# A change to a kernel

A Trainium2 kernel in raw Bass. Each change is traced through the code before it is run; then its result is given, and at the end why.

## The inputs

The reference program's inputs, by name, type and shape:

~~~text
x: float32 [8, 256, 512]
cond_2048: float32 [8, 512]
L0_cond_Wq: float32 [256, 256]
L0_cond_Wk: float32 [256, 256]
L0_cond_Wv: float32 [256, 256]
L0_cond_b: float32 [1]
L0_ffn_gate_W_packed: int32 [4096, 256]
L0_ffn_gate_scales: float32 [4096, 16]
L0_ffn_up_W_packed: int32 [4096, 256]
L0_ffn_up_scales: float32 [4096, 16]
L0_ffn_down_W_packed: int32 [512, 2048]
L0_ffn_down_scales: float32 [512, 128]
~~~

## The kernel

This version passes the check below. Parts that the changes do not touch are left out, as marked.

~~~python
from contextlib import ExitStack
import concourse.bass as bass
import numpy as np
from concourse import mybir
P = 128
B, C, T = 8, 256, 512
F = 4096
NHEAD, DH = 16, 16
CK = C // P
TT = T // P
BLOCK = 32
QUADS = NHEAD // 4
UNIT_HEADS = P // DH
HALF = 64
SLOTS = NHEAD // 2
SEED_ROW = 48
MAX_ROW = 51
STACK_ROWS = 53
SEED_Q = 1024.0
MASK_K = 32768.0
MAX_K = 16.0
SCORE_SCALE = DH ** -0.5
Y_SCALE = 64.0
W_SCALE = 64.0
I_SCALE = 64.0
CODE_SCALE = 2.0 ** 6
UNITS = F // P
GROUP = 4
CHUNKS = B * C // 512
STEPS = CHUNKS * UNITS
RING = 2 * GROUP
IN_RING = GROUP + 1
AHEAD_UNITS = 3
# ... lines 34 to 39 stand in the diff
STACK_DMAS = 10
MAX_DMAS = 2
def build(nc, x, mask, bias, wq, wk, wv, packed, scales, out):
    f32, f16, f8, u32 = mybir.dt.float32, mybir.dt.float16, mybir.dt.float8e4, mybir.dt.uint32
    ALU, ACT, AX = mybir.AluOpType, mybir.ActivationFunctionType, mybir.AxisListType
    ctx = ExitStack()
    with ctx:
        def sb(name, shape, dt):
            return ctx.enter_context(nc.sbuf_tensor(name, shape, dt))
        def ps(name, shape, dt):
            return ctx.enter_context(nc.psum_tensor(name, shape, dt))
        def sem(name):
            return ctx.enter_context(nc.semaphore(name))
# ... lines 53 to 73 stand in the diff
        v_half = wide[:, 2 * stack:2 * stack + 2 * v_words].rearrange(
            "p (u n c d) -> p u n c d", u=2, n=TT * UNIT_HEADS, c=2)
        parts = wide[:, 2 * stack + 2 * v_words:].rearrange("p (u n q) -> p u n q", u=2, q=T)
        qk = [[[parts[:, u, 2 * s + i, :] for i in range(2)] for u in range(2)] for s in range(2)]
        small = sb("small", [P, 2560], f32)
        x_in = small[:, 0:1024].rearrange("p (k t) -> p k t", k=CK)
        w_parts = [[small[:, 1024 + i * 512:1024 + (i + 1) * 512].bitcast(f16).rearrange(
            "p (e k o) -> p e k o", e=2, k=CK)[:, e] for e in range(2)] for i in range(3)]
        gelu = sb("gelu", [P, 2, T], f32)
        inter = sb("inter", [P, T], f32)
        av_sb = sb("av_sb", [P, T], f32)
        y_f = sb("y_f", [P, TT, 64], f32)
        y_rec = sb("y_rec", [P, TT, 4], f32)
        maxima = sb("maxima", [P, 2, 16], f32)
        max_rows = [sb("max_hi", [16, P], f16), sb("max_lo", [16, P], f16)]
        ident = sb("ident", [P, P], f32)
        any_key = sb("any_key", [P, B], f32)
        act_warm = sb("act_warm", [1, 1], f32)
# ... lines 92 to 98 stand in the diff
        mask_s = big[0:B, 4608:5120]
        any_b = big[0:B, 5120:5121]
        bias_b = big[0:B, 5121:5122]
        bias_s = big[0:B, 5122:5123]
        bias_hi = big[0:B, 5124:5125].bitcast(f16)[:, 0:1]
        bias_lo = big[0:B, 5125:5126]
        seed = big[0:B, 5632:5632 + 768].bitcast(f16).rearrange("b (r t) -> b r t", r=3)
        any_dram = nc.dram_tensor("any_keys", [B, 1], f32, kind="Internal").ap()
        seed_dram = nc.dram_tensor("seed_rows", [B, 3, T], f16, kind="Internal").ap()
# ... lines 108 to 117 stand in the diff
            return psum[:, 2 + r % 2 if j < LAST_SHARED else 4 + r, :]
        proj_in = [sem(f"proj_in{i}") for i in range(3)]
# ... lines 120 to 132 left out
        x_hi_s = sem("x_hi_s")
# ... lines 134 to 154 left out
        score_mm = sem("score_mm")
# ... lines 156 to 161 left out
        y_hi_s = sem("y_hi_s")
        y_lo_s = sem("y_lo_s")
        dq_in = [sem("dq_in0"), sem("dq_in1")]
        dq_step = sem("dq_step")
        w_f_s = sem("w_f_s")
        w_hi_s = sem("w_hi_s")
        w_lo_s = sem("w_lo_s")
# ... lines 169 to 174 stand in the diff
        inter_s = sem("inter_s")
        in_hi_s = sem("in_hi_s")
        in_lo_s = sem("in_lo_s")
        sum_mm = sem("sum_mm")
# ... lines 179 to 181 left out
        pool_spare = nc.gpsimd.alloc_register("pool_spare")
        block = ctx.enter_context(nc.Block())
# ... lines 184 to 205 left out
        def plan(g, first, last, shared):
            tile = AHEAD + sum(steps.split().count("m") for steps in PLAN[:g])
            for step in (SHARED_PLAN if shared else PLAN)[g].split():
# ... lines 209 to 218 left out
                if step == "m":
                    quad, at = 1 + tile // 16, tile % 16
# ... lines 221 to 242 left out
        def ffn(c):
            for u in range(UNITS * c, UNITS * (c + 1)):
                for step in ("G0", "G1", "G2", "G3", "U0", "U1", "U2", "U3"):
                    yield u, step, None
                if u >= GROUP and u % GROUP == 0:
# ... lines 248 to 259 stand in the diff
            for n, (b, g, step, _) in enumerate(steps):
                if step == "YN" and g == 0 and b >= SOLO and b % 2 == 0:
                    places = [m for m in range(n, len(steps)) if steps[m][2] == "|"]
                    ready.append(places[1] + 1)
# ... lines 264 to 269 stand in the diff
                for b, g, step, arg in span:
                    yield "attention", b, g, step, arg
# ... lines 272 to 279 left out
        def wait_from(eng, sem, value):
            if not isinstance(value, int) or value > 0:
                eng.wait_ge(sem, value)
        def wait_apart(eng, spare, sem, value):
            eng.wait_ge(sem, value)
            eng.reg_mov(spare, 0)
# ... lines 286 to 293 left out
        def load_x(sp, b):
            sp.dma_start(x_in, x[b].rearrange("(k p) t -> p k t", p=P)).then_inc(x_loaded, 16)
        def load_unit(sp, n):
            wait_from(sp, w_f_s, n - 1)
            sp.dma_start(dq_nibbles[:, n % 2, 1], packed[n]).then_inc(dq_in[n % 2], 16)
            sp.dma_start(dq_scales[:, n % 2],
                         scales[n].unsqueeze(1).broadcast_to([8, 16, WORDS])).then_inc(dq_in[n % 2], 16)
        def spill_unit(sp, n):
            sp.wait_ge(w_lo_s, n + 1)
            sp.dma_start(w_dram[n], w_ring[:, n % RING]).then_inc(w_out[n % RING], 16)
        def reload_unit(sp, n):
# ... lines 305 to 311 stand in the diff
                sp.dma_start(out[(4 * c + r) * P:(4 * c + r + 1) * P, :], acc[:, r, :]).then_inc(stored, 16)
        def load_rows(sp, c):
            wait_from(sp, stored, 64 * c)
            sp.dma_start(acc[:, :, :], x.rearrange("b (k p) t -> p (b k) t", p=P)[:, 4 * c:4 * c + 4, :]).then_inc(acc_in, 16)
# ... lines 316 to 319 left out
        def fill_half(eng, b, side, u, e):
# ... lines 321 to 328 left out
            eng.dma_start(k_stack[r + SEED_ROW:r + SEED_ROW + 3, side, slots, :],
                          seed_dram[b].unsqueeze(1).broadcast_to([3, 4, T])).then_inc(stack_in[u], 16)
        def fill_stack(sp, b, side, u, again):
            sp.wait_ge(qk_out[u], 64 * b + 64)
            if again:
                sp.wait_ge(score_mm, 32 * (b - 2) + 16 * u + 16)
# ... lines 335 to 340 left out
                    "e h (t q) -> e (h t) q", q=P), max_rows[i][:, :]).then_inc(max_in, 16)
# ... lines 342 to 348 stand in the diff
            if n >= RING:
# ... lines 350 to 360 stand in the diff
            done, nibbles = DQ_STEPS * n, dq_nibbles[:, n % 2]
            if k == 0:
                dve.wait_ge(dq_in[n % 2], 32 * (n // 2) + 32)
                nc.vector.tensor_scalar(nibbles[:, 0], nibbles[:, 1], 4, None,
# ... lines 365 to 376 stand in the diff
            load_x(sp, 0)
# ... lines 378 to 400 left out
            load_rows(sp, 0)
            for kind, b, g, step, arg in schedule():
                if kind == "ffn":
                    u, c = b, b // UNITS
# ... lines 405 to 411 stand in the diff
                            spill_unit(sp, n)
                    elif step == "U0" and c and u % UNITS == 1:
# ... lines 414 to 419 stand in the diff
                        load_x(sp, b + 2)
# ... lines 421 to 424 left out
                elif step == "G1":
# ... lines 426 to 431 stand in the diff
        def _(pool):
# ... lines 433 to 437 left out
            nc.gpsimd.memset(v_rows[:, :, :, DH:DH + 1], 1.0 / Y_SCALE).then_inc(fixed, 1)
            pool.wait_ge(fixed, 4)
            nc.gpsimd.memset(ident[:, :], 0.0).then_inc(ident_in, 1)
# ... lines 441 to 460 stand in the diff
                pool.wait_ge(av_done, kk - 2)
                wait_apart(pool, pool_spare, exp_done, 2 * kk + i + 1)
                nc.gpsimd.tensor_copy(p_half[:, half_slot(b, g, k), 0, :, i], p_new[:, i]).then_inc(p_hi_s, 1)
            def clear_v(u):
                wait_apart(pool, pool_spare, av_done, 16 * (HALVED - 1) + 8 * u + 8)
                nc.gpsimd.memset(v_slice(u)[:, :, 0, DH:32], 0.0).then_inc(v_cleared, 1)
                wait_apart(pool, pool_spare, v_cleared, u + 1)
                nc.gpsimd.memset(v_slice(u)[:, :, 0, DH:DH + 1], 1.0 / Y_SCALE).then_inc(v_summed, 1)
            x_low(0)
            def inter_low(u):
                wait_apart(pool, pool_spare, in_hi_s, u + 1)
                nc.gpsimd.tensor_tensor(in_lo[:, u % IN_RING, :], inter[:, :], in_hi[:, u % IN_RING, :],
                                        ALU.subtract).then_inc(in_lo_s, 1)
            for kind, b, g, step, arg in schedule():
                if kind == "ffn":
                    u = b
                    if step == "G1" and u:
# ... lines 478 to 483 stand in the diff
                    x_low(b + 1)
# ... lines 485 to 491 left out
        def _(act):
            def qk_part(b, side, u, first, bank):
# ... lines 494 to 499 left out
                scale = (1.0 if first else 1.0 / W_SCALE) if side else any_now[:, :]
                nc.scalar.activation(qk[side][u][0], bank, ACT.Copy, scale=scale).then_inc(qk_hi, 1)
            def v_part(b, u, first, scale):
# ... lines 503 to 505 left out
                if b >= HALVED:
                    nc.scalar.activation(v_slice(u)[:, :, 0, 0:DH],
                                         p_misc.rearrange("p (n d) -> p n d", d=DH),
                                         ACT.Copy, scale=scale).then_inc(v_hi_s, 1)
                    return
                nc.scalar.activation(v_rows[:, u, :, 0:DH], p_misc.rearrange("p (n d) -> p n d", d=DH),
                                     ACT.Copy, scale=scale).then_inc(v_ready, 1)
# ... lines 513 to 519 stand in the diff
                if not (first and g == 0):
                    act.wait_ge(max_in, 16 * MAX_DMAS * q)
                nc.scalar.activation(max_rows[0][:, :], p_misc[0:16, 0:P], ACT.Copy,
                                     scale=-1.0 / MAX_K).then_inc(max_hi_s, 1)
            act.dma_start(mask_all, mask[0].partition_broadcast(P)).then_inc(mask_in, 16)
            act.dma_start(mask_b, mask).then_inc(seed_in, 16)
            act.dma_start(bias_b, bias.partition_broadcast(B)).then_inc(seed_in, 16)
            act.wait_ge(warm_in, 1)
            nc.scalar.copy(act_warm[:, :], act_warm[:, :]).then_inc(act_own, 1)
# ... lines 529 to 544 left out
            def copy_av(q):
                act.wait_ge(av_done, 4 * q + 4)
                wait_from(act, y_t, q)
                nc.scalar.copy(av_sb[:, :], p_av).then_inc(av_out, 1)
# ... lines 549 to 555 stand in the diff
                if u >= IN_RING:
                    act.wait_ge(sum_mm, 4 * ((u - IN_RING) // GROUP + 1))
                nc.scalar.copy(in_hi[:, u % IN_RING, :], inter[:, :]).then_inc(in_hi_s, 1)
            for kind, b, g, step, arg in schedule():
                if kind == "ffn":
                    u = b
                    if step == "G0" and u:
                        inter_high(u - 1)
                    elif step == "G1" and AHEAD_UNITS <= u + AHEAD_UNITS - 1 < UNITS:
# ... lines 565 to 570 stand in the diff
                    k, i = int(step[1]), int(step[2])
                    act.wait_ge(score_mm, 8 * q + 2 * k + i + 1)
                    wait_from(act, av_done, 4 * q - 3 + k)
                    bank = score_bank(b, i)
                    if b >= HALVED:
                        n = 8 * (q - 4 * HALVED) + 2 * k + i
                        wait_from(act, p_lo_s, n - 1)
                        nc.scalar.activation(p_new[:, i], psum[:, bank:bank + 2, :], ACT.Exp,
                                             scale=SCORE_SCALE).then_inc(exp_done, 1)
                        continue
                    nc.scalar.activation(p_exp[:, k, :, i], psum[:, bank:bank + 2, :], ACT.Exp,
                                         scale=SCORE_SCALE).then_inc(exp_done, 1)
# ... lines 583 to 600 left out
        def _(dve):
# ... lines 602 to 658 left out
            for i in range(3):
                dve.wait_ge(wp_hi_s, i + 1)
                nc.vector.scalar_tensor_tensor(out=w_parts[i][1], in0=w_proj[i], scalar=W_SCALE, in1=w_parts[i][0],
                                               op0=ALU.mult, op1=ALU.subtract).then_inc(wp_lo_s, 1)
# ... lines 663 to 668 left out
            nc.vector.tensor_scalar(any_key[:, :], any_key[:, :], 1.0 / W_SCALE, None, ALU.mult).then_inc(dve_own, 1)
            dve.wait_ge(dve_own, 9)
            def inter_part(u):
# ... lines 672 to 678 stand in the diff
                dve.wait_ge(sum_mm, 4 * j + r + 1)
                if j % (UNITS // GROUP) == 0:
                    dve.wait_ge(acc_in, 16 * (j // (UNITS // GROUP)) + 16)
                else:
# ... lines 683 to 688 stand in the diff
                dve.wait_ge(av_done, kk - 2)
                slot = p_half[:, half_slot(b, g, k), :, :, i]
                nc.vector.tensor_tensor(slot[:, 1], p_new[:, i], slot[:, 0], ALU.subtract).then_inc(p_lo_s, 1)
            def v_low(b, u):
                dve.wait_ge(v_hi_s, 2 * (b - HALVED) + u + 1)
                nc.vector.scalar_tensor_tensor(out=v_slice(u)[:, :, 1, 0:DH],
                                               in0=p_misc.rearrange("p (n d) -> p n d", d=DH),
                                               scalar=1.0 / W_SCALE, in1=v_slice(u)[:, :, 0, 0:DH],
                                               op0=ALU.mult, op1=ALU.subtract).then_inc(v_ready, 1)
            late = None
            for kind, b, g, step, arg in schedule():
                if kind == "attention" and (step[0] == "S" and b >= HALVED or (b, step) == (B, "A2")):
                    if late:
                        p_low(*late)
                    late = (b, g, int(step[1]), int(step[2])) if step[0] == "S" else None
                if kind == "ffn":
                    u, n = b, b + AHEAD_UNITS
                    if step[0] == "G" and step[1] in "012" and n < UNITS:
                        decode(dve, n, int(step[1]))
                    elif step == "G3" and AHEAD_UNITS <= n - 1 < UNITS:
# ... lines 709 to 716 stand in the diff
                elif step == "m":
                    if b < SOLO:
                        reduce_maximum(*of_batch(b, arg[0]), arg[1])
                    elif arg[1] % 2:
                        reduce_pair(*of_batch(b, arg[0]), arg[1] - 1, 4)
# ... lines 722 to 734 left out
        def _(pe):
            def first_qk(side, u, bank):
                for k in range(CK):
                    last = nc.tensor.matmul(bank, w_proj[side][:, k, u * P:(u + 1) * P], x_in[:, k, :],
# ... lines 739 to 809 left out
            def product_v(b, g, k):
# ... lines 811 to 818 left out
                for e in range(2):
                    for i in range(2):
                        r = 64 * e + 32 * i
                        last = nc.tensor.matmul(p_av[r:r + 32, :], v_rows[:, *v_at(g, e, i, k), :],
                                                p_exp[:, k, e, i, :], start=(k == 0), stop=(k == TT - 1))
                last.then_inc(av_done, 1)
            def transpose_y(q):
                pe.wait_ge(av_out, q + 1)
                for t in range(TT):
                    last = nc.tensor.transpose(p_av[:, t * P:(t + 1) * P], av_sb[:, t * P:(t + 1) * P], ident[:, :])
# ... lines 829 to 838 left out
            pe.wait_ge(v_ready, 1)
            pe.wait_ge(ident_in, 2)
# ... lines 841 to 857 stand in the diff
            def gate(u, k):
                if k == 0:
                    if u % UNITS == 0:
                        pe.wait_ge(y_lo_s, 8 * (u // UNITS) + 8)
                    if u < UNITS:
                        pe.wait_ge(w_lo_s, u + 1)
# ... lines 864 to 882 stand in the diff
                    elif j < LAST_SHARED:
                        if r < 2:
                            pe.wait_ge((gelu_s, inter_s)[r], GROUP * j + GROUP + 1)
                        else:
# ... lines 887 to 905 stand in the diff
                    misc = (max_lo_s, q + 1)
                elif step[0] == "S":
                    scores(b, side, g, int(step[1]), int(step[2]))
                elif step == "m":
                    nb, ng = of_batch(b, arg[0])
# ... lines 911 to 924 left out
                elif step[0:2] in WORK and step[2] in "ab":
# ... lines 926 to 936 left out
                    else:
                        part = "QK".index(step[0])
                        project_qk(part, u, piece)
                        misc = (qk_lo, 4 * (b + 1) + 2 * u + part + 1)
def by_parity(a, axis):
    shape = a.shape
    a = a.reshape(*shape[:axis], shape[axis] // 256, 128, 2, *shape[axis + 1:])
    return a.swapaxes(axis + 1, axis + 2).reshape(shape)
def kernel(**inputs):
    import concourse.bacc as bacc
    import numpy as np
    from concourse.bass_utils import run_bass_kernel_spmd
# ... lines 949 to 957 stand in the diff
    arrays = {
        "x": by_parity(given["x"], 2),
# ... lines 960 to 976 left out
~~~

## The check

Each version is built for the chip and then run in the instruction-level simulator with its race detector on. The run must end, and the outputs must be finite and agree with the reference within bounds. A version can fail by a data race, a semaphore race, a deadlock, NaN or inf, wrong values, a read of memory that it has not written, or a refusal by the build. The simulator fills memory that was never written with NaN and refuses most reads of bytes that still belong to an earlier tile.

## Change 1, to the kernel above

~~~diff
--- before.py
+++ after.py
@@ -34,6 +34,13 @@
 LAST_CHUNK = (CHUNKS - 1) * UNITS
 LAST_SHARED = LAST_CHUNK // GROUP - 1
 SOLO = 2
+PAIRS = UNITS // 2
+PAIR_RING = 3
+BLOCKS = 7
+A11, A12, A22, S3, S4, S1, S2 = range(BLOCKS)
+B11, B21, B22, T1, T2, T3, T4 = range(BLOCKS)
+PRODUCTS = ((A11, B11), (S2, T2), (A12, B21), (S1, T1), (S3, T3), (S4, B22), (A22, T4))
+C11, C12, C21, C22 = range(4)
 HALVED = 4
 WORDS = 2 * P + 2 * P + 256
 DQ_STEPS = 3
@@ -53,21 +60,33 @@
         y_hi = sb("y_hi", [P, TT, 4 * C], f16)
         y_lo = sb("y_lo", [P, TT, 4 * C], f16)
         w_ring = sb("w_ring", [P, RING, 2, 2, WORDS], f16)
-        dq_nibbles = sb("dq_nibbles", [P, 2, 2, WORDS // 4], u32)
-        dq_scales = sb("dq_scales", [P, 2, WORDS], f32)
-        dq_size = sb("dq_size", [P, 2, WORDS // 4], u32)
-        dq_code = sb("dq_code", [P, 2, WORDS // 4], u32)
-        dq_w = sb("dq_w", [P, 2, WORDS], f32)
+        dq = sb("dq", [P, 4608], f32)
+        dq_scales = dq[:, 0:2 * WORDS].rearrange("p (n w) -> p n w", n=2)
+        dq_w = dq[:, 2 * WORDS:4 * WORDS].rearrange("p (e w) -> p e w", e=2)
+        dq_nibbles = dq[:, 4 * WORDS:5 * WORDS].bitcast(u32).rearrange("p (n e w) -> p n e w", n=2, e=2)
+        dq_size, dq_code = (dq[:, 5 * WORDS + i * WORDS // 2:5 * WORDS + (i + 1) * WORDS // 2].bitcast(u32).rearrange(
+            "p (e w) -> p e w", e=2) for i in range(2))
+        pair_w = dq[:, 0:2048].rearrange("p (u h w) -> p u h w", u=2, h=2)
+        s_sums = dq[:, 2048:3072].rearrange("p (n w) -> p n w", n=2)
+        s_half = dq[:, 3072:4096].bitcast(f16).rearrange("p (n a w) -> p n a w", n=2, a=2)
+        f_dram = nc.dram_tensor("w_whole", [UNITS, P, 2, 512], f32, kind="Internal").ap()
+        s_dram = nc.dram_tensor("w_sums", [PAIRS, P, 4, 2, 512], f16, kind="Internal").ap()
         w_dram = nc.dram_tensor("w_parts", [UNITS, P, 2, 2, WORDS], f16, kind="Internal").ap()
         big = sb("big", [P, 8192], f32)
         p_exp = big[:, :].rearrange("p (k e i q) -> p k e i q", k=TT, e=2, i=2)
         p_new = big[:, 0:2048].rearrange("p (n e q) -> p n e q", n=2, e=2)
         p_half = big[:, 2048:8192].bitcast(f16).rearrange("p (s c e i q) -> p s c e i q", s=3, c=2, e=2, i=2)
+        pair_c = big[:, 0:4096].rearrange("p (r m n t) -> p r m n t", r=2, m=2, n=4)
+        u2 = big[:, 4096:4608].rearrange("p (m t) -> p m t", m=2)
+        pair_in = [big[:, 4608 + i * 1536:6144 + i * 1536].bitcast(f16).rearrange("p (r w) -> p r w", r=PAIR_RING)
+                   for i in range(2)]
         acc = sb("acc", [P, 4, T], f32)
         stack = NHEAD * T
         wide = sb("wide", [P, 3 * stack], f16)
         q_stack = wide[:, 0:stack].rearrange("p (b s q) -> p b s q", b=2, q=T)
         k_stack = wide[:, stack:2 * stack].rearrange("p (b s q) -> p b s q", b=2, q=T)
+        fast_w = [store[:, 0:BLOCKS * 1024].rearrange("p (n a w) -> p n a w", n=BLOCKS, a=2) for store in (
+            dq[:, :].bitcast(f16), wide[:, 0:BLOCKS * 1024], wide[:, BLOCKS * 1024:2 * BLOCKS * 1024])]
         v_words = TT * NHEAD * 32
         v_rows = wide[:, 2 * stack:2 * stack + 2 * v_words].bitcast(f32).rearrange(
             "p (u n d) -> p u n d", u=2, n=TT * UNIT_HEADS)
@@ -92,7 +111,11 @@
         any_now = sb("any_now", [P, 1], f32)
         in_hi = sb("in_hi", [P, IN_RING, T], f16)
         in_lo = sb("in_lo", [P, IN_RING, T], f16)
-        x_parts = [sb("x_hi", [P, 2, T], f16), sb("x_lo", [P, 2, T], f16)]
+        x_halves = sb("x_halves", [P, 2, 2, T], f16)
+        x_parts = [x_halves[:, 0], x_halves[:, 1]]
+        t_parts = [small[:, 0:1024].bitcast(f16).rearrange("p (n t) -> p n t", n=8),
+                   x_halves[:, :].rearrange("p a k t -> p (a k t)").rearrange("p (n t) -> p n t", n=8)]
+        t_f = small[:, 1024:1536].rearrange("p (n k c) -> p n k c", n=4, k=2)
         w_proj = [big[:, 6400 + i * 512:6400 + (i + 1) * 512].rearrange("p (k o) -> p k o", k=CK) for i in range(3)]
         mask_all = big[:, 0:T]
         mask_b = big[0:B, 4096:4608]
@@ -108,10 +131,8 @@
         qk_dram = nc.dram_tensor("qk_parts", [2, 4, DH, UNIT_HEADS, T], f16, kind="Internal").ap()
         psum = ps("psum", [P, 8, 512], f32)
         p_av, p_misc = psum[:, 6, :], psum[:, 7, :]
-        def gate_bank(u):
-            return psum[:, 0 if u > LAST_CHUNK and u % 2 else 2, :]
-        def up_bank(u):
-            return psum[:, 1 if u > LAST_CHUNK and u % 2 else 3, :]
+        def part_bank(n):
+            return psum[:, n % 4, :]
         def score_bank(b, i):
             return 2 * i if b < SOLO else 0
         def out_bank(j, r):
@@ -169,6 +190,21 @@
         acc_in = sem("acc_in")
         w_out = [sem(f"w_out{i}") for i in range(RING)]
         w_in = [sem(f"w_in{i}") for i in range(RING)]
+        f_out = sem("f_out")
+        pair_w_in = sem("pair_w_in")
+        s_f_s = sem("s_f_s")
+        s_hi_s = sem("s_hi_s")
+        s_lo_s = sem("s_lo_s")
+        s_out = sem("s_out")
+        t_step = sem("t_step")
+        fast_in = [sem(f"fast_in{i}") for i in range(PAIR_RING)]
+        part_mm = sem("part_mm")
+        part_kept = sem("part_kept")
+        part_sum = sem("part_sum")
+        pair_gelu = sem("pair_gelu")
+        pair_inter = sem("pair_inter")
+        pair_hi = sem("pair_hi")
+        pair_lo = sem("pair_lo")
         gate_mm = sem("gate_mm")
         up_mm = sem("up_mm")
         gelu_s = sem("gelu_s")
@@ -248,12 +284,26 @@
                     for r in range(4):
                         for i in range(GROUP):
                             yield u, "D", (u // GROUP - 1, r, i)
-            if c == CHUNKS - 1:
-                for step in ("G0", "G1"):
-                    yield STEPS, step, None
-                for i in range(GROUP):
-                    for r in range(4):
-                        yield STEPS, "D", (STEPS // GROUP - 1, r, i)
+        def last_chunk():
+            late = []
+            for r in range(PAIRS):
+                for n in range(len(PRODUCTS)):
+                    for m in range(2):
+                        if late and (n, m) in ((0, 0), (1, 0), (2, 0)):
+                            yield r - 1, late.pop(0), None
+                        yield r, "product", (n, m)
+                late = ["gelu", "inter", "halves"]
+                if r % 2 == 0:
+                    for row in range(4):
+                        for i in range(GROUP):
+                            if i == 1 and late:
+                                yield r, late.pop(0), None
+                            yield r, "D", (LAST_SHARED + r // 2, row, i)
+            for step in late:
+                yield PAIRS - 1, step, None
+            for i in range(GROUP):
+                for row in range(4):
+                    yield PAIRS, "D", (STEPS // GROUP - 1, row, i)
         def schedule():
             steps = list(attention())
             ready = []
@@ -264,6 +314,10 @@
             for b, g, step, arg in steps[:ready[0]]:
                 yield "attention", b, g, step, arg
             for c in range(CHUNKS):
+                if c == CHUNKS - 1:
+                    for r, name, part in last_chunk():
+                        yield "fast", r, None, name, part
+                    return
                 rest = list(ffn(c))
                 span = steps[ready[c]:ready[c + 1]] if c < CHUNKS - 1 else []
                 left = sum(step == "|" for _, _, step, _ in span)
@@ -305,7 +359,67 @@
             group_free(sp, n)
             if n < UNITS + RING:
                 sp.wait_ge(w_out[n % RING], 16 * (UNITS // RING))
-            sp.dma_start(w_ring[:, n % RING], w_dram[n % UNITS]).then_inc(w_in[n % RING], 16)
+            if n < LAST_CHUNK:
+                sp.dma_start(w_ring[:, n % RING], w_dram[n % UNITS]).then_inc(w_in[n % RING], 16)
+            else:
+                sp.dma_start(w_ring[:, n % RING, :, :, 512:WORDS], w_dram[n % UNITS, :, :, :, 512:WORDS]).then_inc(
+                    w_in[n % RING], 16)
+        def spill_whole(sp, n):
+            sp.wait_ge(w_f_s, n + 1)
+            sp.dma_start(f_dram[n], dq_w[:, :, 0:512]).then_inc(f_out, 16)
+        def load_pair(sp, p):
+            if p == 0:
+                sp.wait_ge(w_lo_s, UNITS)
+            else:
+                sp.wait_ge(s_f_s, 4 * p)
+                sp.wait_ge(s_lo_s, 2 * p - 1)
+            sp.wait_ge(f_out, 16 * UNITS)
+            for i in range(2):
+                for h in range(2):
+                    sp.dma_start(pair_w[:, i, h].rearrange("p (e w) -> p e w", e=2),
+                                 f_dram[2 * p + i, :, :, 256 * h:256 * h + 256]).then_inc(pair_w_in, 16)
+        def spill_sums(sp, p, i):
+            sp.wait_ge(s_lo_s, 2 * p + i + 1)
+            sp.dma_start(s_dram[p, :, 2 * i:2 * i + 2], s_half).then_inc(s_out, 16)
+        def load_fast(sp, r):
+            if r == 0:
+                sp.wait_ge(s_f_s, 4 * PAIRS)
+            elif r < PAIR_RING:
+                sp.wait_ge(score_mm, 8 * 4 * B)
+            else:
+                sp.wait_ge(part_mm, len(PRODUCTS) * (r - PAIR_RING + 1))
+            sp.wait_ge(s_out, 32 * PAIRS)
+            slot = fast_w[r % PAIR_RING]
+            for block, n, h in ((A11, 2 * r, 0), (A12, 2 * r, 1), (A22, 2 * r + 1, 1)):
+                sp.dma_start(slot[:, block].rearrange("p a (e w) -> p (a e) w", e=2),
+                             w_dram[n, :, :, :, 256 * h:256 * h + 256].rearrange("p a e w -> p (a e) w")).then_inc(
+                                 fast_in[r % PAIR_RING], 16)
+            sp.dma_start(slot[:, S3:BLOCKS], s_dram[r]).then_inc(fast_in[r % PAIR_RING], 16)
+        def weight_sums(pool, p, n):
+            even, odd = pair_w[:, 0], pair_w[:, 1]
+            if n == 0:
+                wait_apart(pool, pool_spare, pair_w_in, 64 * p + 64)
+                nc.gpsimd.tensor_tensor(even[:, 0], even[:, 0], odd[:, 0], ALU.subtract).then_inc(s_f_s, 1)
+                wait_from(pool, s_lo_s, 2 * p)
+                wait_apart(pool, pool_spare, s_f_s, 4 * p + 1)
+                nc.gpsimd.tensor_tensor(s_sums[:, 1], odd[:, 1], even[:, 0], ALU.subtract).then_inc(s_f_s, 1)
+            else:
+                wait_apart(pool, pool_spare, s_f_s, 4 * p + 2)
+                nc.gpsimd.tensor_tensor(even[:, 1], even[:, 1], s_sums[:, 1], ALU.subtract).then_inc(s_f_s, 1)
+                nc.gpsimd.tensor_tensor(s_sums[:, 0], odd[:, 0], odd[:, 1], ALU.add).then_inc(s_f_s, 1)
+        def sums_of(i):
+            return s_sums if i else pair_w[:, 0]
+        def sums_hi(act, p, i):
+            act.wait_ge(s_f_s, 4 * p + 4)
+            wait_from(act, s_out, 16 * (2 * p + i))
+            nc.scalar.activation(s_half[:, :, 0], sums_of(i), ACT.Copy, scale=CODE_SCALE * W_SCALE).then_inc(s_hi_s, 1)
+        def sums_lo(dve, p, i):
+            dve.wait_ge(s_hi_s, 2 * p + i + 1)
+            nc.vector.scalar_tensor_tensor(out=s_half[:, :, 1], in0=sums_of(i), scalar=CODE_SCALE * W_SCALE,
+                                           in1=s_half[:, :, 0], op0=ALU.mult, op1=ALU.subtract).then_inc(s_lo_s, 1)
+        def sums_turn(u):
+            w = u - UNITS
+            return (w // 3, w % 3) if 0 <= w < 3 * PAIRS else (PAIRS, 0) if w == 3 * PAIRS else (None, None)
         def store_rows(sp, c):
             for r in range(4):
                 sp.wait_ge(acc_add, 4 * ((c + 1) * UNITS // GROUP - 1) + r + 1)
@@ -342,7 +456,8 @@
         def weight_f(pool, n):
             pool.wait_ge(dq_step, DQ_STEPS * n + DQ_STEPS)
             wait_from(pool, w_lo_s, n)
-            nc.gpsimd.tensor_tensor(dq_w[:, :, :], dq_code[:, :, :].bitcast(f8),
+            wait_from(pool, f_out, 16 * n)
+            nc.gpsimd.tensor_tensor(dq_w, dq_code.bitcast(f8),
                                     dq_scales[:, n % 2].unsqueeze(1).broadcast_to([P, 2, WORDS]),
                                     ALU.mult).then_inc(w_f_s, 1)
         def weight_hi(act, n):
@@ -350,11 +465,11 @@
                 group_free(act, n)
                 act.wait_ge(w_out[n % RING], 16 * (n // RING))
             act.wait_ge(w_f_s, n + 1)
-            nc.scalar.activation(w_ring[:, n % RING, 0], dq_w[:, :, :], ACT.Copy,
+            nc.scalar.activation(w_ring[:, n % RING, 0], dq_w, ACT.Copy,
                                  scale=CODE_SCALE * W_SCALE).then_inc(w_hi_s, 1)
         def weight_lo(dve, n):
             dve.wait_ge(w_hi_s, n + 1)
-            nc.vector.scalar_tensor_tensor(out=w_ring[:, n % RING, 1], in0=dq_w[:, :, :], scalar=CODE_SCALE * W_SCALE,
+            nc.vector.scalar_tensor_tensor(out=w_ring[:, n % RING, 1], in0=dq_w, scalar=CODE_SCALE * W_SCALE,
                                            in1=w_ring[:, n % RING, 0], op0=ALU.mult,
                                            op1=ALU.subtract).then_inc(w_lo_s, 1)
         def decode(dve, n, k):
@@ -365,12 +480,12 @@
                                         ALU.logical_shift_left).then_inc(dq_step, 1)
             elif k == 1:
                 dve.wait_ge(dq_step, done + 1)
-                nc.vector.tensor_scalar(dq_size[:, :, :], nibbles, 2, 0x1C1C1C1C, ALU.logical_shift_right,
+                nc.vector.tensor_scalar(dq_size, nibbles, 2, 0x1C1C1C1C, ALU.logical_shift_right,
                                         ALU.bitwise_and).then_inc(dq_step, 1)
             else:
                 dve.wait_ge(dq_step, done + 2)
                 wait_from(dve, w_f_s, n)
-                nc.vector.scalar_tensor_tensor(out=dq_code[:, :, :], in0=nibbles, scalar=0x80808080, in1=dq_size[:, :, :],
+                nc.vector.scalar_tensor_tensor(out=dq_code, in0=nibbles, scalar=0x80808080, in1=dq_size,
                                                op0=ALU.bitwise_and, op1=ALU.bitwise_or).then_inc(dq_step, 1)
         @block.sync
         def _(sp):
@@ -405,7 +520,7 @@
                     if step == "G0" and u < STEPS:
                         if u + AHEAD_UNITS + 1 < UNITS:
                             load_unit(sp, u + AHEAD_UNITS + 1)
-                        if UNITS <= u + GROUP - 1 < STEPS:
+                        if UNITS <= u + GROUP - 1 < LAST_CHUNK + GROUP:
                             reload_unit(sp, u + GROUP - 1)
                     elif step == "U2" and u + AHEAD_UNITS - 1 < UNITS:
                         for n in range(0 if u == 0 else u + AHEAD_UNITS - 1, u + AHEAD_UNITS):
@@ -414,6 +529,29 @@
                         store_rows(sp, c - 1)
                     elif step == "G2" and c and u % UNITS == 2:
                         load_rows(sp, c)
+                    elif step == "U3" and u + AHEAD_UNITS < UNITS:
+                        spill_whole(sp, u + AHEAD_UNITS)
+                    elif step == "G1" and u == LAST_CHUNK - 8:
+                        load_fast(sp, 0)
+                    elif step == "G1" and sums_turn(u)[1] == 0 and sums_turn(u)[0] < PAIRS:
+                        load_pair(sp, sums_turn(u)[0])
+                    elif step == "G3" and sums_turn(u)[1] == 0 and sums_turn(u)[0] > 0:
+                        spill_sums(sp, sums_turn(u)[0] - 1, 1)
+                    elif step == "G3" and sums_turn(u)[1] == 2:
+                        spill_sums(sp, sums_turn(u)[0], 0)
+                elif kind == "fast":
+                    if (b, step, arg) == (0, "product", (0, 0)):
+                        reload_unit(sp, LAST_CHUNK + GROUP - 1)
+                        for r in (1, 2):
+                            load_fast(sp, r)
+                    elif step == "product" and arg == (0, 0) and PAIR_RING <= b + 2 < PAIRS and b > 0:
+                        load_fast(sp, b + 2)
+                    if step == "product" and arg == (1, 0) and 2 * b + 4 < UNITS:
+                        for n in (2 * b + 4, 2 * b + 5):
+                            reload_unit(sp, LAST_CHUNK + n)
+                    if step == "product" and arg == (0, 1) and b == 1:
+                        store_rows(sp, CHUNKS - 2)
+                        load_rows(sp, CHUNKS - 1)
                 elif step == "X":
                     if b + 2 < B:
                         sp.wait_ge(x_lo_s, b + 2)
@@ -426,6 +564,8 @@
                     fill_stack(sp, b + 1, 1 - b % 2, 1, b > 0)
                 elif step in ("L2", "L3") and b < SOLO:
                     load_unit(sp, int(step[1]))
+                elif step in ("h0", "h1", "h2") and b < SOLO:
+                    spill_whole(sp, int(step[1]))
             store_rows(sp, CHUNKS - 1)
             sp.wait_ge(stored, 64 * CHUNKS)
         @block.gpsimd
@@ -441,20 +581,49 @@
             pool.wait_ge(ident_in, 1)
             nc.gpsimd.affine_select(out=ident[:, :], in_=ident[:, :], compare_op=ALU.not_equal, fill=1.0, base=0,
                                     pattern=[[-1, P]], channel_multiplier=1).then_inc(ident_in, 1)
+            def quad_of(y, g):
+                return y[:, :, g // 2 * P:g // 2 * P + P].rearrange(
+                    "p t (e l c) -> p t e l c", e=2, l=2)[:, :, :, g % 2, :]
             def split_y(b, g):
                 q = 4 * b + g
-                hi, lo = (y[:, :, b % 4 * C + g // 2 * P:b % 4 * C + g // 2 * P + P].rearrange(
-                    "p t (e l c) -> p t e l c", e=2, l=2)[:, :, :, g % 2, :] for y in (y_hi, y_lo))
-                f = y_f[:, :, :].rearrange("p t (e c) -> p t e c", e=2)
                 if b >= 4:
                     pool.wait_ge(up_mm, UNITS * (b // 2 - 1))
                 wait_apart(pool, pool_spare, y_norm, q + 1)
+                if b == B - 1:
+                    split_sums(q, g)
+                    return
+                hi, lo = (quad_of(y[:, :, b % 4 * C:b % 4 * C + C], g) for y in (y_hi, y_lo))
+                f = y_f[:, :, :].rearrange("p t (e c) -> p t e c", e=2)
                 nc.gpsimd.tensor_copy(hi, f).then_inc(y_hi_s, 1)
                 wait_apart(pool, pool_spare, y_hi_s, q + 1)
                 nc.gpsimd.tensor_tensor(lo, f, hi, ALU.subtract).then_inc(y_lo_s, 1)
+            def split_sums(q, g):
+                done = 8 * g
+                f12, f22 = (y_f[:, i:i + 2].rearrange("p t (e c) -> p t e c", e=2) for i in (0, 2))
+                t = [t_f[:, i].rearrange("p t (e c) -> p t e c", e=2) for i in range(4)]
+                b11, b21, b22 = ([quad_of(y[:, k:k + 2, n * C:n * C + C], g) for y in (y_hi, y_lo)]
+                                 for k, n in ((0, 2), (2, 2), (2, 3)))
+                sums = t_f.rearrange("p n k (e c) -> p (n k) e c", e=2)
+                t_hi, t_lo = (quad_of(part, g) for part in t_parts)
+                nc.gpsimd.tensor_tensor(t[0], f12, b11[0], ALU.subtract).then_inc(t_step, 1)
+                nc.gpsimd.tensor_tensor(t[2], f22, f12, ALU.subtract).then_inc(t_step, 1)
+                wait_apart(pool, pool_spare, t_step, done + 1)
+                nc.gpsimd.tensor_tensor(t[0], t[0], b11[1], ALU.subtract).then_inc(t_step, 1)
+                nc.gpsimd.tensor_copy(b22[0], f22).then_inc(t_step, 1)
+                wait_apart(pool, pool_spare, t_step, done + 3)
+                nc.gpsimd.tensor_tensor(t[1], f22, t[0], ALU.subtract).then_inc(t_step, 1)
+                wait_apart(pool, pool_spare, t_step, done + 5)
+                nc.gpsimd.tensor_tensor(t[3], b21[0], t[1], ALU.subtract).then_inc(t_step, 1)
+                nc.gpsimd.tensor_tensor(b22[1], f22, b22[0], ALU.subtract).then_inc(t_step, 1)
+                wait_apart(pool, pool_spare, t_step, done + 6)
+                nc.gpsimd.tensor_tensor(t[3], t[3], b21[1], ALU.add).then_inc(t_step, 1)
+                wait_apart(pool, pool_spare, t_step, done + 8)
+                nc.gpsimd.tensor_copy(t_hi, sums).then_inc(y_hi_s, 1)
+                wait_apart(pool, pool_spare, y_hi_s, q + 1)
+                nc.gpsimd.tensor_tensor(t_lo, sums, t_hi, ALU.subtract).then_inc(y_lo_s, 1)
             def x_low(b):
                 pool.wait_ge(x_hi_s, b + 1)
-                nc.gpsimd.tensor_tensor(x_parts[1][:, :, :], x_in, x_parts[0][:, :, :],
+                nc.gpsimd.tensor_tensor(x_parts[1], x_in, x_parts[0],
                                         ALU.subtract).then_inc(x_lo_s, 1)
             def p_high(b, g, k, i):
                 kk = 4 * (4 * b + g) + k
@@ -478,6 +647,15 @@
                         inter_low(u - 1)
                     elif step == "U0" and u + AHEAD_UNITS < UNITS:
                         weight_f(pool, u + AHEAD_UNITS)
+                    elif step in ("G2", "U2") and sums_turn(u)[1] == 1:
+                        weight_sums(pool, sums_turn(u)[0], step == "U2")
+                elif kind == "fast":
+                    if (b, step, arg) == (0, "product", (1, 0)):
+                        inter_low(LAST_CHUNK - 1)
+                    elif step == "halves":
+                        wait_apart(pool, pool_spare, pair_hi, b + 1)
+                        nc.gpsimd.tensor_tensor(pair_in[1][:, b % PAIR_RING], pair_c[:, b % 2, 1].rearrange("p n t -> p (n t)"),
+                                                pair_in[0][:, b % PAIR_RING], ALU.subtract).then_inc(pair_lo, 1)
                 elif step == "YN":
                     split_y(*((b, g - 1) if g else (b - 1, 3)))
                 elif step == "XH":
@@ -513,7 +691,7 @@
             def x_high(b):
                 act.wait_ge(x_loaded, 16 * b + 16)
                 wait_from(act, v_proj, 2 * b)
-                nc.scalar.copy(x_parts[0][:, :, :], x_in).then_inc(x_hi_s, 1)
+                nc.scalar.copy(x_parts[0], x_in).then_inc(x_hi_s, 1)
             def max_part(b, g, first):
                 q = 4 * b + g
                 act.wait_ge(max_t, q + 1)
@@ -549,7 +727,7 @@
             def gelu_part(u):
                 act.wait_ge(gate_mm, u + 1)
                 wait_from(act, inter_s, u - 1)
-                nc.scalar.activation(gelu[:, u % 2, :], gate_bank(u), ACT.Gelu_apprx_tanh,
+                nc.scalar.activation(gelu[:, u % 2, :], psum[:, 2, :], ACT.Gelu_apprx_tanh,
                                      scale=1.0 / (Y_SCALE * W_SCALE)).then_inc(gelu_s, 1)
             def inter_high(u):
                 act.wait_ge(inter_s, u + 1)
@@ -565,6 +743,29 @@
                         weight_hi(act, u + AHEAD_UNITS - 1)
                     elif step == "G3":
                         gelu_part(u)
+                    elif step == "G2" and sums_turn(u)[1] == 2:
+                        sums_hi(act, sums_turn(u)[0], 0)
+                    elif step == "U3" and sums_turn(u)[1] == 2:
+                        sums_hi(act, sums_turn(u)[0], 1)
+                    continue
+                if kind == "fast":
+                    c = pair_c[:, b % 2]
+                    if (b, step, arg) == (0, "product", (0, 0)):
+                        inter_high(LAST_CHUNK - 1)
+                    elif step == "product" and arg == (0, 1):
+                        act.wait_ge(part_mm, len(PRODUCTS) * b + 1)
+                        wait_from(act, pair_lo, b - 1)
+                        nc.scalar.copy(c[:, :, C11], part_bank(len(PRODUCTS) * b).rearrange(
+                            "p (m t) -> p m t", m=2)).then_inc(part_kept, 1)
+                    elif step == "gelu":
+                        act.wait_ge(part_sum, len(PRODUCTS) * b + len(PRODUCTS))
+                        nc.scalar.activation(c[:, 0], c[:, 0], ACT.Gelu_apprx_tanh,
+                                             scale=1.0 / (Y_SCALE * W_SCALE)).then_inc(pair_gelu, 1)
+                    elif step == "halves":
+                        act.wait_ge(pair_inter, b + 1)
+                        if b >= PAIR_RING:
+                            act.wait_ge(sum_mm, 4 * (LAST_SHARED + 1 + (b - PAIR_RING) // 2 + 1))
+                        nc.scalar.copy(pair_in[0][:, b % PAIR_RING], c[:, 1].rearrange("p n t -> p (n t)")).then_inc(pair_hi, 1)
                     continue
                 q, first = 4 * b + g, b == 0
                 if step[0] == "S":
@@ -672,7 +873,7 @@
                 dve.wait_ge(gelu_s, u + 1)
                 dve.wait_ge(up_mm, u + 1)
                 wait_from(dve, in_lo_s, u)
-                nc.vector.scalar_tensor_tensor(out=inter[:, :], in0=up_bank(u),
+                nc.vector.scalar_tensor_tensor(out=inter[:, :], in0=psum[:, 3, :],
                                                scalar=I_SCALE / (Y_SCALE * W_SCALE),
                                                in1=gelu[:, u % 2, :], op0=ALU.mult, op1=ALU.mult).then_inc(inter_s, 1)
             def add_rows(j, r):
@@ -683,6 +884,20 @@
                     dve.wait_ge(acc_add, 4 * (j - 1) + r + 1)
                 nc.vector.scalar_tensor_tensor(out=acc[:, r, :], in0=out_bank(j, r), scalar=1.0 / (I_SCALE * W_SCALE),
                                                in1=acc[:, r, :], op0=ALU.mult, op1=ALU.add).then_inc(acc_add, 1)
+            def sum_part(r, n):
+                c, at = pair_c[:, r % 2], len(PRODUCTS) * r
+                bank = part_bank(at + n).rearrange("p (m t) -> p m t", m=2)
+                dve.wait_ge(part_mm, at + n + 1)
+                if n == 1:
+                    dve.wait_ge(part_kept, r + 1)
+                    wait_from(dve, part_sum, at)
+                    nc.vector.tensor_tensor(u2, bank, c[:, :, C11], ALU.add).then_inc(part_sum, 1)
+                    return
+                dve.wait_ge(part_sum, at + {2: 1, 3: 2, 4: 3, 5: 5, 6: 6}[n])
+                if n == 4:
+                    nc.vector.tensor_tensor(c[:, :, C21], bank, u2, ALU.add).then_inc(part_sum, 1)
+                dst, src = {2: (C11, C11), 3: (C12, None), 4: (C22, C12), 5: (C12, C12), 6: (C21, C21)}[n]
+                nc.vector.tensor_tensor(c[:, :, dst], bank, u2 if src is None else c[:, :, src], ALU.add).then_inc(part_sum, 1)
             def p_low(b, g, k, i):
                 kk = 4 * (4 * b + g) + k
                 dve.wait_ge(p_hi_s, 2 * (kk - 16 * HALVED) + i + 1)
@@ -709,8 +924,22 @@
                         weight_lo(dve, n - 1)
                     elif step == "U3":
                         inter_part(u)
+                    elif step == "U0" and sums_turn(u)[1] == 2:
+                        sums_lo(dve, sums_turn(u)[0], 0)
+                    elif step == "G3" and sums_turn(u)[1] == 0 and sums_turn(u)[0] > 0:
+                        sums_lo(dve, sums_turn(u)[0] - 1, 1)
                     elif step == "D" and arg[2] == GROUP - 1:
                         add_rows(arg[0], arg[1])
+                elif kind == "fast":
+                    if step == "D" and arg[2] == GROUP - 1:
+                        add_rows(arg[0], arg[1])
+                    elif step == "product" and arg[0] and arg[1]:
+                        sum_part(b, arg[0])
+                    elif step == "inter":
+                        c = pair_c[:, b % 2]
+                        dve.wait_ge(pair_gelu, b + 1)
+                        nc.vector.scalar_tensor_tensor(out=c[:, 1], in0=c[:, 1], scalar=I_SCALE / (Y_SCALE * W_SCALE),
+                                                       in1=c[:, 0], op0=ALU.mult, op1=ALU.mult).then_inc(pair_inter, 1)
                 elif step == "any":
                     if b < B - 1:
                         nc.vector.tensor_copy(any_now[:, :], any_key[:, b + 1:b + 2]).then_inc(any_set, 1)
@@ -841,17 +1070,15 @@
             transpose_maxima(0, 0)
             for n in range(AHEAD):
                 early_tile(1, n)
-            def three_products(dst, u, cols, k):
+            def three_products(dst, u, m, k):
                 w, c = w_ring[:, u % RING], u // UNITS % 2
-                cols = slice(cols + k // 2 * P, cols + k // 2 * P + P)
+                cols = slice((k // 2 * 2 + m) * P, (k // 2 * 2 + m) * P + P)
                 hi, lo = (y[:, k, 512 * c:512 * c + 512] for y in (y_hi, y_lo))
                 nc.tensor.matmul(dst, w[:, 0, k % 2, cols], hi, start=(k == 0), stop=False)
                 nc.tensor.matmul(dst, w[:, 0, k % 2, cols], lo, start=False, stop=False)
                 return nc.tensor.matmul(dst, w[:, 1, k % 2, cols], hi, start=False, stop=(k == TT - 1))
             def wait_bank(u, used, freed):
-                if u > LAST_CHUNK:
-                    wait_from(pe, freed, u - 1)
-                elif u > GROUP and u % GROUP == 1:
+                if u > GROUP and u % GROUP == 1:
                     pe.wait_ge(acc_add, 4 * (u // GROUP - 1) + used + 3)
                 else:
                     wait_from(pe, freed, u)
@@ -864,19 +1091,23 @@
                     else:
                         pe.wait_ge(w_in[u % RING], 16 * (u // RING - UNITS // RING) + 16)
                     wait_bank(u, 0, gelu_s)
-                last = three_products(gate_bank(u), u, 0, k)
+                last = three_products(psum[:, 2, :], u, 0, k)
                 if k == TT - 1:
                     last.then_inc(gate_mm, 1)
             def up(u, k):
                 if k == 0:
                     wait_bank(u, 1, inter_s)
-                last = three_products(up_bank(u), u, 2 * P, k)
+                last = three_products(psum[:, 3, :], u, 1, k)
                 if k == TT - 1:
                     last.then_inc(up_mm, 1)
             def down(j, r, i):
                 u = GROUP * j + i
-                if r == 0:
+                if r == 0 and j <= LAST_SHARED:
                     pe.wait_ge(in_lo_s, u + 1)
+                elif r == 0:
+                    for n in (u - u % 2, u - u % 2 + 1):
+                        pe.wait_ge(w_in[n % RING], 16 * (n // RING - UNITS // RING) + 16)
+                    pe.wait_ge(pair_lo, (u - LAST_CHUNK) // 2 + 1)
                 if i == 0:
                     if j > LAST_SHARED:
                         pe.wait_ge(acc_add, 4 * (j - 1) + r + 1)
@@ -887,19 +1118,58 @@
                             pe.wait_ge(acc_add, 4 * j + r - 1)
                 slot = u % RING - u % 2
                 w_hi, w_lo = (w_ring[:, slot:slot + 2, p, u % 2, 4 * P:4 * P + 256] for p in range(2))
-                dst, rows, s = out_bank(j, r), slice(r * P, (r + 1) * P), u % IN_RING
-                nc.tensor.matmul(dst, in_hi[:, s, rows], w_hi, start=(i == 0), stop=False)
-                nc.tensor.matmul(dst, in_hi[:, s, rows], w_lo, start=False, stop=False)
-                last = nc.tensor.matmul(dst, in_lo[:, s, rows], w_hi, start=False, stop=(i == GROUP - 1))
+                dst, rows = out_bank(j, r), slice(r * P, (r + 1) * P)
+                if j <= LAST_SHARED:
+                    v_hi, v_lo = (v[:, u % IN_RING, rows] for v in (in_hi, in_lo))
+                else:
+                    n = (u - LAST_CHUNK) // 2 % PAIR_RING
+                    v_hi, v_lo = (v[:, n, T * (u % 2):T * (u % 2) + T][:, rows] for v in pair_in)
+                nc.tensor.matmul(dst, v_hi, w_hi, start=(i == 0), stop=False)
+                nc.tensor.matmul(dst, v_hi, w_lo, start=False, stop=False)
+                last = nc.tensor.matmul(dst, v_lo, w_hi, start=False, stop=(i == GROUP - 1))
                 if i == GROUP - 1:
                     last.then_inc(sum_mm, 1)
+            def product(r, n, m):
+                t = len(PRODUCTS) * r + n
+                if m == 0:
+                    if n == 0:
+                        pe.wait_ge(fast_in[r % PAIR_RING], 64 * (r // PAIR_RING) + 64)
+                    if t < 2:
+                        pe.wait_ge(y_lo_s, 4 * B)
+                    elif t < 4:
+                        pe.wait_ge((gelu_s, inter_s)[t - 2], LAST_CHUNK)
+                    elif (t - 4) % len(PRODUCTS) == 0:
+                        pe.wait_ge(part_kept, (t - 4) // len(PRODUCTS) + 1)
+                    else:
+                        q, k = divmod(t - 4, len(PRODUCTS))
+                        pe.wait_ge(part_sum, len(PRODUCTS) * q + {1: 1, 2: 2, 3: 3, 4: 5, 5: 6, 6: 7}[k])
+                block, moving = PRODUCTS[n]
+                dst = part_bank(t)[:, C * m:C * m + C]
+                for k in range(2):
+                    w = [fast_w[r % PAIR_RING][:, block, a, (2 * k + m) * P:(2 * k + m + 1) * P] for a in range(2)]
+                    if moving >= T1:
+                        y = [part[:, 2 * (moving - T1) + k] for part in t_parts]
+                    else:
+                        col = (3 if moving == B22 else 2) * C
+                        y = [part[:, k + (0 if moving == B11 else 2), col:col + C] for part in (y_hi, y_lo)]
+                    nc.tensor.matmul(dst, w[0], y[0], start=(k == 0), stop=False)
+                    nc.tensor.matmul(dst, w[0], y[1], start=False, stop=False)
+                    last = nc.tensor.matmul(dst, w[1], y[0], start=False, stop=(k == 1))
+                if m == 1:
+                    last.then_inc(part_mm, 1)
             misc = None
             for kind, b, g, step, arg in schedule():
                 if kind == "ffn":
                     if step == "D":
                         down(*arg)
-                    elif b < STEPS:
+                    else:
                         (gate if step[0] == "G" else up)(b, int(step[1]))
+                    continue
+                if kind == "fast":
+                    if step == "D":
+                        down(*arg)
+                    elif step == "product":
+                        product(b, *arg)
                     continue
                 q, side = 4 * b + g, b % 2
                 if step == "any":
@@ -949,9 +1219,9 @@
     given = {k: np.asarray(v) for k, v in inputs.items()}
     def ffn_units(gate, up, down):
         r = gate.shape[0] // 2
-        g, u = (a.reshape(2, r, F // P, P).transpose(2, 1, 0, 3).reshape(F // P, r, 2 * P) for a in (gate, up))
+        gu = np.stack([a.reshape(2, r, F // P, P).transpose(2, 1, 0, 3) for a in (gate, up)], axis=3).reshape(F // P, r, 4 * P)
         d = down.reshape(F // 256, r, 2, 256).transpose(0, 2, 1, 3).reshape(F // P, r, 256)
-        return np.ascontiguousarray(np.concatenate([g, u, d], axis=2))
+        return np.ascontiguousarray(np.concatenate([gu, d], axis=2))
     gate_w, up_w = (by_parity(given[f"L0_ffn_{n}_W_packed"], 0).T for n in ("gate", "up"))
     gate_s, up_s = (by_parity(given[f"L0_ffn_{n}_scales"], 0).T for n in ("gate", "up"))
     down_w, down_s = (by_parity(given[f"L0_ffn_down_{n}"], 0).T for n in ("W_packed", "scales"))
~~~

### Trace

1. Hunks in order.
- Constants: PAIRS=16, PAIR_RING=3, seven weight blocks, seven products (Strassen-Winograd form).
- Buffers: five dq tensors become views of `dq` [128,4608] f32; `pair_w`, `s_sums`, `s_half`, `fast_w[0]` alias it; `fast_w[1..2]` alias `wide`; `pair_c`, `u2`, `pair_in` alias `big`; new DRAM `f_dram`, `s_dram`.
- `x_halves`, `t_parts`, `t_f` alias `small` and the x halves.
- `part_bank` uses banks 0-3; new semaphores; `last_chunk` replaces the last ffn chunk.
- SP: `reload_unit` narrowed for the last chunk, `spill_whole`, `load_pair`, `spill_sums`, `load_fast`.
- Pool: `weight_sums`, `split_sums`, halves. ACT: `sums_hi`, gelu, halves. DVE: `sums_lo`, `sum_part`, inter.
- PE: gate/up column order, `down`, `product`. Host: gate and up interleaved.

2. Sizes. WORDS=768. `dq` columns: scales 0:1536, w 1536:3072, nibbles 3072:3840 (768 words = 2·2·192), size 3840:4224 (384=2·192), code 4224:4608. It ends at 4608. The old total was 768+1536·4... nibbles 768, scales 1536, size 384, code 384, w 1536 = 4608 words, so no growth. `fast_w[0]` needs 7168 f16 of 9216. `wide` 3·8192=24576; two slots need 14336, inside the q and k stacks (16384). `pair_in` ends at 6144+1536=7680 of 8192; each view 1536 words = 3072 f16 = 3·1024. Shapes close.

3. Algebra. Let A11, A12 be halves of the even unit and A21, A22 of the odd one. `weight_sums`: even0 = A11−A21 = S3; s_sums1 = A22−S3 = A21+A22−A11 = S2; even1 = A12−S2 = S4; s_sums0 = A21+A22 = S1. `sums_of(0)` = pair_w[:,0] = (S3,S4); `sums_of(1)` = s_sums = (S1,S2). Blocks S3,S4,S1,S2 match indices 3..6. T: t0=B12−B11=T1; t2=B22−B12=T3; t1=B22−T1=T2; t3=B21−T2=−T4. Winograd: C21 = U3 − A22·(T2−B21) = U3 + A22·(B21−T2). t3 is B21−T2, added. The sign fits.

4. Sums. P1=A11B11 kept in C11; n=1: u2=P1+S2T2; n=2: C11=P1+A12B21; n=3: C12=u2+S1T1; n=4: C21=u2+S3T3, C22=C12+S3T3, which is u2+S1T1+S3T3, right; n=5: C12+S4B22, right; n=6: C21+A22T4. Pieces m=0,1 sit in columns 256·m; C layout `[m, n, t]` carries gate in m=0, up in m=1. Counts: n=1→1, n=2→2, n=3→3, n=4→4,5, n=5→6, n=6→7. The waits {2:1,3:2,4:3,5:5,6:6}: n=5 needs C12 with both n=3 (3) and the C22 read (5), covered. Inside n=4 neither instruction depends on the other: C21 reads u2, C22 reads C12. n=6 waits 6.

5. Which rows are row halves and column halves? Contraction: `quad_of(y[:,k:k+2,...])` with TT=4: k index 0-1 is the upper contraction half for B1x and 2-3 for B2x. The token columns: C=256 wide, n=2 is batch 6, n=3 batch 7 (b%4=3). B11 = y k 0-1 at n=2; B21 = k 2-3 at n=2; B12 = batch 7 k 0-1; B22 = batch 7 k 2-3. f12 = y_f[:,0:2], f22 = y_f[:,2:4]. The weights of the earlier chunks: three_products uses w[:, a, k%2, (k//2·2+m)·P], a being the high or low half, so k//2=1 picks the high 256 columns. A12 with h=1 takes columns 256:512, both e. Inside it the block is [e, 256] flat, and `(2k+m)P` with k=e picks e·256+m·128. Right: m=0 gate, m=1 up. Host: stack axis=3 after transpose(2,1,0,3) gives [unit, r, half, gu, P], flattening half·2+gu. Agrees with `(k//2*2+m)`.

6. But A21 is the odd unit low half: pair_w[:,1,0]=odd0. Output rows: even unit's output gets C11,C12, odd's C21,C22. `pair_c[:, r%2, m, n, t]` n order C11,C12,C21,C22 × 256 flattened as 1024: even unit 0:512, tokens batch 6 then 7. `down` uses T·(u%2). Rows r·128 in 512 tokens. Consistent.

7. Does y for batches 6, 7 get overwritten, or missing? B==7 path no longer writes y_hi at k 0-1 of batch 7, nor reads it: products use B22 with col 3C and k+2 only. B12 is used only in T1 and T3. y_hi at n=3 from batch 3 is stale there, unread. b22 write hazard with earlier chunk: batch 7 ≥4 waits up_mm ≥ 32·2=64, before y_norm.

8. split_sums semaphores. t_step per g is 8: steps t0(1), t2(2), t0'(3), b22hi(4), t1(5), t3(6), b22lo(7), t3'(8). t_step≥done+3 for t0': could other increments meet it? Pool is one engine; its instructions complete in dispatch order per core, and the semaphore increments when all cores are done. In-order completion gives count 3 = t0'. t3 reads t1 (5). b22lo at 7 reads b22hi, increment 4, awaited by done+5. t3' waits done+6 for t3. `t_hi` waits all 8. `y_hi_s` and `y_lo_s` increment once per quad; b22 lo finished by t_step 8 before y_lo_s, so `pe.wait_ge(y_lo_s, 32)` covers it transitively. b11[1] from batch 6 lo: cross-quad reads at the same partitions, Pool itself wrote them long before, but is a wait on them observed? Pool waited only y_hi_s of batch 6; the y_lo_s of batch 6 quad g is written by Pool four quads earlier. Is it observed? For quad g of batch 7, y_norm q+1 from DVE could carry it: DVE must wait y_lo_s for reuse of y_f (line left out). This closes on the printed side as far as it goes.

9. t_f at small[1024:1536]; reuse across g: next quad t[0] written after the previous quad's t_lo read it. Order: y_norm q+1 requires y_f free, which likely carries y_lo_s q (left out). w_parts live in small 1024:2560, used by first projections in b==0 (`first_qk`); t_f writes come much later. `t_parts[0]` aliases x_in: load_x(b+2) ends with b=7; x_in last read is x_low(7), and t_parts[1] aliases x_halves, last read by the projections for batch 7. Do PE projections of batch 7 finish before split of (7,0)? y_norm for batch 7 follows av, scores, and the projections of Q,K,V for 7. V projection of both units precedes av? Unit u=1 of V and QK cover heads 8-15, i.e. groups 2,3. Could group 0's split happen before unit 1's projections? Batch 7's Q and K projections appear as work within batch 6's steps (`qk_lo, 4*(b+1)+...`), so PE order does them before batch 7's av. `split_y(b,g-1)` runs at a YN. PE completes matmuls in order, so av_done of batch 7 covers them.

10. Weight path timing. spill_whole(n) waits w_f_s n+1, reads dq_w; weight_f(n) waits f_out 16·n. One DMA per n, with n's 16 reached only after all previous; the next spill starts only after w_f_s n+1, which itself waits f_out 16n. So no two in flight. Deadlock? spill for n=0..2 is at steps h0..h2 with b<SOLO; if those appear for both b=0 and b=1, each unit would be spilled twice and the count would grow. The line that schedules the h steps is left out. The passing `load_unit` for L2 and L3 carries the same `b < SOLO` guard, and a second load there would already break `dq_in`, but this does not settle h.

11. Sums pipeline, p=0, then p=15. `load_pair(0)` at u=32 waits `w_lo_s` 32 and `f_out` 512, so every dq reader is done. Pool at u=33 waits `pair_w_in` 64. ACT at u=34 waits `s_f_s` 4, then `s_out` 16 before its second half. `load_pair(p)` waits `s_f_s` 4p and `s_lo_s` 2p−1, so both pair_w readers are finished. p=15 loads at u=77, and its last spill is at u=80 G3. `load_fast(0)` at u=88 waits `s_out` 512. One forward wait remains: SP at G3 needs DVE's `sums_lo` at U0. It loops only if an attention step between them needs a later SP DMA; that split is left out.

12. Last chunk. Banks: t=0,1 wait `y_lo_s` 32, t=2 `gelu_s` 96, t=3 `inter_s` 96, t=4 `part_kept` 1, t=8 `part_sum` 5, t=11 `part_kept` 2; each names the reader of t−4. Down sums use banks 4-7. The m=1 start clears only bits, after m=0 has ended. Slots: r=3 waits `part_mm` 7, and the stacks wait `score_mm` 256. `pair_c` for b=2 waits `pair_lo` 1. `pair_in` for b=3 waits `sum_mm` 100, group 24, issued in r=2 before b=3's halves in r=4.

13. Reloads: 96-98 in the ffn, 99 at r=0, then 100 to 127 for b=0..13. Unit 104 at b=2 presumably needs group 24 (`group_free` is left out), whose D waits only on 96-99 and pairs 0,1. `store_rows(2)` needs group 23, emitted in r=0, and `add_rows(24)` waits `acc_in` 64. No cycle appears.

14. No certain fault was found. The riskiest new access is `t_parts` over the x halves; PE order before `av_done` and then `y_norm` closes it, provided the unseen V projection comes first. The forecast is a pass, with residual risk in the forward wait and in the unseen schedule.

Verdict before the run: it passes the check (chance of passing: 77 in 100).

### Result

The version passed the check.

## Why change 1 passed

A near version failed with a data race:

~~~text
RaceCondition: Single-core race (core 0)
READ(w_ring) without proper synchronization with prior op WRITE(w_ring) that updates w_in7 to 192, but this READ only waited on w_in7 >= 176. The prior op is SDMA packets on HWDGE queue of SP (qSPDynamicHW) engines 0,1,2,3,4,5,6,7,8,9,10,11,12,13,14,15 (#632 on engine 0).
Prior Instruction I-1082 :  SP DMACopy wait:S[sum_mm]>=120 out=[dt.float16@w_ring_set+22016:[[24576, 128], [768, 4], [1, 256]]] in=[dt.float16@w_parts_set+12190208:[[768, 512], [1, 1], [1, 256]]] queue=qSPDynamicHW mode=Copy oob_is_err=True cce_op=AluOpType.bypass single_packet=False ant_dge_precooked=False  update:S[w_in7]+=16
[cut]
~~~

From that version to this one:

~~~diff
--- before.py
+++ after.py
@@ -1106,5 +1106,6 @@
                     pe.wait_ge(in_lo_s, u + 1)
                 elif r == 0:
-                    pe.wait_ge(w_in[u % RING], 16 * (u // RING - UNITS // RING) + 16)
+                    for n in (u - u % 2, u - u % 2 + 1):
+                        pe.wait_ge(w_in[n % RING], 16 * (n // RING - UNITS // RING) + 16)
                     pe.wait_ge(pair_lo, (u - LAST_CHUNK) // 2 + 1)
                 if i == 0:
~~~

In `down`, `w_ring[:, slot:slot+2, p, u % 2, 4 * P:4 * P + 256]` reads the slots of both units of a pair, whichever unit `u` is. Each unit arrives by its own DMA with its own `w_in`.

Before the change, and still in earlier chunks, `gate(u, 0)` waited on `w_in` for every reloaded unit before its group's sums were issued on PE. The last chunk has no `gate`; `product` reads `fast_w` and waits on `fast_in`. So `down` must wait itself, and the loop `for n in (u - u % 2, u - u % 2 + 1)` does so before the first read.

The near version waited on `w_in[u % RING]` only. Its message names the write to `w_in7` at 192, which is unit 127 (127 // 8 = 15, 16·(15−4)+16). The offset 22016 = 7·3072+512 is slot 7, and `sum_mm` 120 is the end of group 29. The 176 already waited for is unit 119. The reader is not printed; likely it is `down` with u = 126, which reads slots 6 and 7 after waiting on `w_in6` alone.

The rule, from the Trainium skill's page "DMA: Bandwidth & Descriptors": a DMA's data has landed once its semaphore's full count has arrived, a partial count does not show it, and completion is not FIFO per issuing engine. The message agrees.

On a chip. No chip run of this version is shown, and a pass in the simulator leaves that open.

The trace in hindsight. The forecast was right, but no step tested the deciding place. Step 13 noted that group 24's "D waits only on 96-99 and pairs 0,1", which is false in "only", since `down` with `j > LAST_SHARED` also waits on `acc_add`, and it never set the two-slot read against the two waits.

Step 12 is false in "each names the reader of t−4": products 0 to 3 have no product t−4; they wait on `y_lo_s`, `gelu_s` and `inter_s`. Step 2's "768+1536·4" is 6912; its itemised 4608 is right. Step 9 is false in naming `first_qk` as the user of `w_parts`: its printed matmul reads `w_proj` and `x_in`, and the matmuls that read `w_parts` are left out.

Steps 8, 9, 10, 11 and 13 rested partly on left-out lines. The pass settles, for the simulator, step 10's doubt over the h steps and step 11's forward wait. The message's `sum_mm` 120 for unit 127 fits step 13's presumption about `group_free`.

To carry over. When a change removes the stage that waited for each loaded slot, check every later read spanning several slots, and count one completion wait for each slot's own semaphore.
